# A change to a kernel

A Trainium2 kernel in Tile for eight cores. Each change is traced through the code before it is run; then its result is given, and at the end why.

## The inputs

From the reference program:

~~~python
kernel_name = 'mk_cond_resid_d2_seqx_r4_2562d1'
~~~

The reference program's inputs, by name, type and shape, before any split over the cores:

~~~text
x: bfloat16 [64, 64, 512]
cond_2048: bfloat16 [64, 512]
L0_cond_W_ih: bfloat16 [512, 1536]
L0_cond_W_hh: bfloat16 [512, 1536]
L0_cond_b_ih: bfloat16 [1536]
L0_cond_b_hh: bfloat16 [1536]
L1_cond_ada_w: bfloat16 [512, 3072]
L1_cond_ada_b: bfloat16 [3072]
L1_cond_qkv_w: bfloat16 [512, 6144]
L1_cond_qkv_b: bfloat16 [6144]
L1_cond_out_w: bfloat16 [2048, 512]
L1_cond_out_b: bfloat16 [512]
L1_cond_ffn_w1: bfloat16 [512, 2048]
L1_cond_ffn_b1: bfloat16 [2048]
L1_cond_ffn_w2: bfloat16 [2048, 512]
L1_cond_ffn_b2: bfloat16 [512]
~~~

## The kernel

This version passes the check below.

~~~python
from contextlib import ExitStack
import concourse.bass as bass
import concourse.tile as tile
from concourse import mybir
from concourse.masks import make_identity
F32 = mybir.dt.float32
BF16 = mybir.dt.bfloat16
AF = mybir.ActivationFunctionType
ALU = mybir.AluOpType
AX = mybir.AxisListType
def input_shard_spec():
    ax = ("core_a", "core_b", "hbm")
    return {"x": (ax, None, None), "cond_2048": (ax, None)}
def kernel(tc, ins, outs):
    nc = tc.nc
    P = 128
    x, cond = ins["x"], ins["cond_2048"]
    out = outs[0]
    pe, dve, act, pool_e = nc.tensor, nc.vector, nc.scalar, nc.gpsimd
    act.preload_act_table_set("sigmoid_and_others")
    with ExitStack() as es:
        es.enter_context(tc.block(schedule_with_timeline_sim=True))
        cp = es.enter_context(tc.sbuf_pool(name="const", bufs=1))
        pf = es.enter_context(tc.psum_pool(name="psf", bufs=3))
        qp = es.enter_context(tc.sbuf_pool(name="qk", bufs=1))
        gru_es = ExitStack()
        gp = gru_es.enter_context(tc.sbuf_pool(name="gru", bufs=1))
        sp = gru_es.enter_context(tc.sbuf_pool(name="st", bufs=2))
        wes = ExitStack()
        wp = wes.enter_context(tc.sbuf_pool(name="qkvw", bufs=1, side="right"))
        pp = gru_es.enter_context(tc.psum_pool(name="ps", bufs=1))
        condt = cp.tile([8, 512], BF16, name="condt")
        braw = cp.tile([24, P], BF16, name="braw")
        braw2 = cp.tile([96, P], BF16, name="braw2")
        xt = [gp.tile([P, 512], BF16, name=f"xt{c}") for c in range(4)]
        def xload(c, eng):
            for b in range(8):
                eng.dma_start(out=xt[c][16 * b:16 * b + 16, :], in_=x[b, 16 * c:16 * c + 16, :])
        xload(0, nc.sync)
        nc.scalar.dma_start(out=condt[:], in_=cond[:, :])
        for r0, nm in ((0, "L0_cond_b_ih"), (12, "L0_cond_b_hh")):
            nc.scalar.dma_start(out=braw[r0:r0 + 12, :], in_=ins[nm].rearrange("(a p) -> a p", p=P))
        wih = gp.tile([P, 4, 1536], BF16, name="wih")
        whh = gp.tile([P, 4, 1536], BF16, name="whh")
        def wload(dst, name, eng=nc.sync, cols=None):
            v = ins[name].rearrange("(k p) n -> p k n", p=P)
            for k in range(dst.shape[1]):
                eng.dma_start(out=dst[:, k, :], in_=v[:, k, :] if cols is None else v[:, k, cols])
        wload(wih, "L0_cond_W_ih")
        wload(whh, "L0_cond_W_hh")
        r0 = 0
        for nm, n in (("L1_cond_ada_b", 24), ("L1_cond_qkv_b", 48), ("L1_cond_out_b", 4), ("L1_cond_ffn_b1", 16),
                      ("L1_cond_ffn_b2", 4)):
            nc.sync.dma_start(out=braw2[r0:r0 + n, :], in_=ins[nm].rearrange("(a p) -> a p", p=P))
            r0 += n
        for c in range(1, 4):
            xload(c, nc.sync)
        adaw = [sp.tile([P, 4, 512], BF16, name="adaw") for _ in range(6)]
        for i in range(6):
            wload(adaw[i], "L1_cond_ada_w", cols=slice(i * 512, (i + 1) * 512))
        qkvw = wp.tile([P, 4, 6144], BF16, name="qkvw")
        wload(qkvw, "L1_cond_qkv_w")
        ow = cp.tile([P, 16, 512], BF16, name="ow")
        ow_v = ins["L1_cond_out_w"].rearrange("(k p) n -> p k n", p=P)
        for i in range(4):
            nc.sync.dma_start(out=ow[:, 4 * i:4 * i + 4, :], in_=ow_v[:, 4 * i:4 * i + 4, :])
        ident = cp.tile([P, P], BF16, name="ident")
        make_identity(nc, ident[:])
        ones = cp.tile([P, P], BF16, name="ones")
        pool_e.memset(ones[:], 1.0 / 512)
        onef = cp.tile([P, P], BF16, name="onef")
        pool_e.memset(onef[:], 1.0)
        mhalf = cp.tile([P, 2], F32, name="mhalf")
        pool_e.memset(mhalf[:], -0.5)
        def ftile(shape, dt=F32):
            return pf.tile(shape, dt, name="f")
        xT = cp.tile([P, 4, 8, 64], BF16, name="xT")
        def xtrans(c):
            pt = ftile([P, 4, 8, 16], BF16)
            for k in range(4):
                pe.transpose(pt[:, k].rearrange("p b t -> p (b t)"), xt[c][:, k * P:(k + 1) * P], ident[:])
            (act.copy if c % 2 else dve.tensor_copy)(xT[:, :, :, 16 * c:16 * c + 16], pt[:])
        xtrans(0)
        bias = cp.tile([P, 24], F32, name="bias")
        pt = ftile([P, 24], BF16)
        pe.transpose(pt[:], braw[:], ident[:24, :24])
        dve.tensor_copy(bias[:], pt[:])
        bsum = cp.tile([P, 12], F32, name="bsum")
        dve.tensor_add(bsum[:, 0:8], bias[:, 0:8], bias[:, 12:20])
        dve.tensor_copy(bsum[:, 8:12], bias[:, 8:12])
        H = [sp.tile([P, 2, 8, 2], BF16, name=f"H{i}", bufs=4) for i in range(2)]
        condT = cp.tile([P, 4, 8], BF16, name="condT")
        pt = ftile([P, 4, 8], BF16)
        for k in range(4):
            pe.transpose(pt[:, k], condt[:, k * P:(k + 1) * P], ident[:8, :8])
        for i in range(2):
            dve.tensor_copy(H[i][:, :, :, 1], pt[:, 2 * i:2 * i + 2])
        dve.tensor_copy(condT[:], pt[:])
        GR = [gp.tile([P, 64, 2, 8], BF16, name=f"GR{i}") for i in range(2)]
        GNZ = [gp.tile([P, 64, 48], BF16, name=f"GNZ{i}") for i in range(2)]
        for i in range(2):
            for j in range(2):
                dve.tensor_copy(GNZ[i][:, :, 16 * j:16 * j + 16:2],
                                bias[:, 20 + 2 * i + j:21 + 2 * i + j].unsqueeze(2).to_broadcast([P, 64, 8]))
        def gi(t0, nt):
            ts = slice(t0, t0 + nt)
            for g2 in range(6):
                ps = ftile([P, 2, 8, nt])
                for j in range(2):
                    g = 2 * g2 + j
                    for k in range(4):
                        pe.matmul(ps[:, j], lhsT=wih[:, k, g * P:(g + 1) * P], rhs=xT[:, k, :, ts],
                                  start=(k == 0), stop=(k == 3))
                i = g2 % 2
                if g2 < 2:
                    d = GR[i][:, ts]
                elif g2 < 4:
                    d = GNZ[i][:, ts, 32:48].rearrange("p t (j b) -> p t j b", j=2)
                else:
                    d = GNZ[i][:, ts, 1:32:2].rearrange("p t (j b) -> p t j b", j=2)
                if i == 0:
                    dve.tensor_add(d.rearrange("p t j b -> p j b t"), ps[:],
                                   bsum[:, 2 * g2:2 * g2 + 2].unsqueeze(2).unsqueeze(3).to_broadcast([P, 2, 8, nt]))
                else:
                    for j in range(2):
                        act.activation(d[:, :, j].rearrange("p t b -> p b t"), ps[:, j], AF.Identity,
                                       bias=bsum[:, 2 * g2 + j:2 * g2 + j + 1])
        D0r = [[gp.tile([P, 16, 2], F32, name=f"D0r{i}{h}") for i in range(2)] for h in range(2)]
        D0z = [[gp.tile([P, 16, 2], F32, name=f"D0z{i}{h}") for i in range(2)] for h in range(2)]
        for t_ in D0r[0] + D0z[0] + D0r[1] + D0z[1]:
            pool_e.memset(t_[:], 0.0)
        y = cp.tile([P, 4, 8, 64], BF16, name="y")
        def fl(ap):
            return ap.rearrange("p a b -> p (a b)")
        REP = 4
        def step(t, H):
            hk = [H[k // 2][:, k % 2, :, 1].unsqueeze(1).to_broadcast([P, REP, 8]) for k in range(4)]
            R = [pp.tile([P, REP, 16], F32, name=f"R{i}") for i in range(2)]
            NZ = [pp.tile([P, REP, 48], F32, name=f"NZ{i}") for i in range(2)]
            SS = pp.tile([P, 2, 32], F32, name="SS")
            for i in range(2):
                pe.matmul(R[i][:, 0], lhsT=ident[:], rhs=GR[i][:, t], start=True, stop=False, skip_group_check=True)
                pe.matmul(NZ[i][:, 0], lhsT=ident[:], rhs=GNZ[i][:, t], start=True, stop=False, skip_group_check=True)
            def mm(i, gate, ks):
                for j in range(2):
                    g = gate * 4 + 2 * i + j
                    if gate == 0:
                        o = R[i][:, :, 8 * j:8 * j + 8]
                    elif gate == 2:
                        o = NZ[i][:, 0:REP, 16 * j:16 * j + 16:2]
                    else:
                        o = NZ[i][:, 0:REP, 32 + 8 * j:40 + 8 * j]
                    for k in ks:
                        pe.matmul(o, lhsT=whh[:, k, g * P:(g + 1) * P], rhs=hk[k], start=False, stop=(k == 3),
                                  skip_group_check=True)
            for gate in (0, 2, 1):
                mm(0, gate, (0, 1))
            mm(0, 0, (2, 3))
            mm(0, 2, (2, 3))
            mm(1, 0, (0, 1, 2, 3))
            mm(0, 1, (2, 3))
            mm(1, 2, (0, 1, 2, 3))
            mm(1, 1, (0, 1, 2, 3))
            Hn = []
            for i in range(2):
                dr, dz = D0r[i][t % 2], D0z[i][t % 2]
                S = SS[:, i]
                d1 = sp.tile([P, 16, 2], F32, name=f"d1{i}")
                zt = sp.tile([P, 16], F32, name=f"zt{i}")
                act.activation(dr[:, :, 1], R[i][:, 0], AF.Sigmoid)
                dve.tensor_tensor_scan(S, fl(dr[:]), NZ[i][:, 0, 0:32], 0.0, ALU.mult, ALU.add)
                act.activation(zt[:], NZ[i][:, 0, 32:48], AF.Sigmoid)
                dve.tensor_mul(d1[:, :, 1], zt[:], fl(H[i][:, :, :, 1]))
                act.activation(dz[:, :, 1], NZ[i][:, 0, 32:48], AF.Sigmoid, scale=-1.0)
                act.activation(d1[:, :, 0], SS[:, i, 1:32:2], AF.Tanh)
                h_ = sp.tile([P, 2, 8, 2], BF16, name=f"H{i}", bufs=4)
                dve.tensor_tensor_scan(h_[:].rearrange("p k b c -> p (k b c)"), fl(dz[:]), fl(d1[:]), 0.0, ALU.mult, ALU.add)
                Hn.append(h_)
            for i in range(2):
                pool_e.tensor_add(y[:, 2 * i:2 * i + 2, :, t], xT[:, 2 * i:2 * i + 2, :, t], Hn[i][:, :, :, 1])
            return Hn
        B_ADA, B_QKV, B_OUT, B_F1, B_F2 = 0, 24, 72, 76, 92
        bias2 = cp.tile([P, 96], F32, name="bias2")
        biasb = cp.tile([P, 96], BF16, name="biasb")
        def bias_load():
            pt = ftile([P, 96], BF16)
            pe.transpose(pt[:], braw2[:], ident[:96, :96])
            dve.tensor_copy(bias2[:], pt[:])
            pool_e.tensor_copy(biasb[:], bias2[:])
        ada = cp.tile([P, 24, 8], F32, name="ada")
        def ada_all():
            for i in range(6):
                ps = ftile([P, 4, 8])
                for j in range(4):
                    for k in range(4):
                        pe.matmul(ps[:, j], lhsT=adaw[i][:, k, j * P:(j + 1) * P], rhs=condT[:, k],
                                  start=(k == 0), stop=(k == 3))
                dve.scalar_tensor_tensor(
                    ada[:, 4 * i:4 * i + 4, :], ps[:], 1.0 if i in (1, 4) else 0.0,
                    bias2[:, B_ADA + 4 * i:B_ADA + 4 * i + 4].unsqueeze(2).to_broadcast([P, 4, 8]), ALU.add, ALU.add)
        def layernorm(src, dst, i_sh, b0, nb, nt, pool, fast):
            n = nb * nt
            kw = max(1, 256 // n)
            ps = ftile([P, nb, nt])
            for k in range(4):
                pe.matmul(ps[:], lhsT=ones[:], rhs=src[:, k], start=(k == 0), stop=(k == 3))
            yc = pool.tile([P, 4, nb, nt], BF16, name="yc")
            sq = pool.tile([P, 4, nb, nt], BF16, name="sq")
            eng = dve if fast else pool_e
            for k in range(0, 4, kw):
                kr = slice(k, k + kw)
                dve.tensor_sub(yc[:, kr], src[:, kr], ps[:].unsqueeze(1).to_broadcast([P, kw, nb, nt]))
                eng.tensor_mul(sq[:, kr], yc[:, kr], yc[:, kr])
            yield
            m = (n + P - 1) // P
            p_ = min(n, P)
            ps2 = ftile([p_, m])
            for j in range(m):
                for k in range(4):
                    pe.matmul(ps2[:, j:j + 1], lhsT=sq[:, k].rearrange("p b t -> p (b t)")[:, j * p_:(j + 1) * p_],
                              rhs=ones[:, 0:1], start=(k == 0), stop=(k == 3))
            ve = pool.tile([p_, m], F32, name="ve")
            dve.tensor_scalar(ve[:], ps2[:], 1e-6, None, op0=ALU.add)
            rs = pool.tile([p_, m], F32, name="rs")
            pool_e.tensor_tensor(rs[:], ve[:], mhalf[:p_, 0:m], op=ALU.pow)
            dg = pool.tile([p_, m, p_], BF16, name="dg")
            for j in range(m):
                dve.tensor_scalar(dg[:, j], ident[:p_, :p_], rs[:, j:j + 1], None, op0=ALU.mult)
            yield
            ps3 = ftile([P, nb, nt])
            pf3 = ps3[:].rearrange("p b t -> p (b t)")
            for j in range(m):
                pe.matmul(pf3[:, j * p_:(j + 1) * p_], lhsT=onef[:p_, :], rhs=dg[:, j], start=True, stop=True)
            for k in range(0, 4, kw):
                kr = slice(k, k + kw)
                def mod(i_):
                    return ada[:, 4 * i_ + k:4 * i_ + k + kw, b0:b0 + nb].unsqueeze(3).to_broadcast([P, kw, nb, nt])
                dve.tensor_mul(yc[:, kr], yc[:, kr], ps3[:].unsqueeze(1).to_broadcast([P, kw, nb, nt]))
                e2 = eng if k < 3 else pool_e
                e2.tensor_mul(yc[:, kr], yc[:, kr], mod(i_sh + 1))
                e2.tensor_add(dst[:, kr], yc[:, kr], mod(i_sh))
        x1 = cp.tile([P, 4, 2, 8, 32], BF16, name="x1")
        q = qp.tile([P, 16, 8, 64], BF16, name="q", offset=0)
        kk = qp.tile([P, 16, 8, 64], BF16, name="kk", offset=16384)
        V = [[cp.tile([P, 2048], BF16, name=f"V{u}{g}") for g in range(2)] for u in range(2)]
        def x1ts(t0, nt):
            return x1[:, :, t0 // 32, :, t0 % 32:t0 % 32 + nt]
        def ln1(t0, nt, fast=False):
            for _ in layernorm(y[:, :, :, t0:t0 + nt], x1ts(t0, nt), 0, 0, 8, nt, sp, fast):
                pass
        def qkproj(t0, nt, heads):
            ts = slice(t0, t0 + nt)
            x1v = x1ts(t0, nt)
            hw = 256 // (8 * nt)
            for h0 in heads[::hw]:
                for isk in range(2):
                    ps = ftile([P, hw, 8, nt])
                    for j in range(hw):
                        c = (16 * isk + h0 + j) * P
                        for k in range(4):
                            pe.matmul(ps[:, j], lhsT=qkvw[:, k, c:c + P], rhs=x1v[:, k], start=(k == 0), stop=(k == 3))
                    if isk:
                        act.copy(kk[:, h0:h0 + hw, :, ts], ps[:])
                    else:
                        dve.tensor_add(q[:, h0:h0 + hw, :, ts], ps[:],
                                       bias2[:, B_QKV + h0:B_QKV + h0 + hw].unsqueeze(2).unsqueeze(3)
                                       .to_broadcast([P, hw, 8, nt]))
        def qk(t0, nt):
            ln1(t0, nt)
            qkproj(t0, nt, range(16))
        def vproj(u, g, tail=False):
            w = 512 if tail else 256
            for n in range(2048 // w):
                ps = ftile([P, w])
                for k in range(4):
                    pe.matmul(ps[:], lhsT=x1[:, k, u, 4 * g:4 * g + 4, :].rearrange("p b t -> p (b t)"),
                              rhs=qkvw[:, k, 4096 + n * w:4096 + (n + 1) * w], start=(k == 0), stop=(k == 3))
                (act.copy if tail or n % 2 else dve.tensor_copy)(V[u][g][:, n * w:(n + 1) * w], ps[:])
        gi(0, 16)
        for c in range(4):
            for t in range(16 * c, 16 * c + 16):
                H = step(t, H)
            if c < 3:
                xtrans(c + 1)
                gi(16 * c + 16, 16)
        bias_load()
        ada_all()
        qk(0, 16)
        qk(16, 16)
        vproj(0, 0)
        vproj(0, 1)
        qk(32, 16)
        qk(48, 8)
        obias = cp.tile([P, 4], F32, name="obias")
        pso = ftile([P, 4])
        for d in range(4):
            for h in range(16):
                pe.matmul(pso[:, d:d + 1], lhsT=ow[:, h, d * P:(d + 1) * P], rhs=biasb[:, B_QKV + 32 + h:B_QKV + 33 + h],
                          start=(h == 0), stop=(h == 15))
        dve.tensor_add(obias[:], pso[:], bias2[:, B_OUT:B_OUT + 4])
        ln1(56, 8, True)
        gru_es.close()
        tp = es.enter_context(tc.sbuf_pool(name="tail", bufs=1, reuse_waits="tile"))
        every = [qp.tile([P, 8, 512], BF16, name=f"every{i}", offset=8192 * i) for i in range(4)]
        w1 = tp.tile([P, 4, 2048], BF16, name="w1")
        t2 = es.enter_context(tc.sbuf_pool(name="tail2", bufs=2, reuse_waits="tile"))
        pq = es.enter_context(tc.psum_pool(name="pst", bufs=5, reuse_waits="tile"))
        wload(w1, "L1_cond_ffn_w1")
        def qtile(shape, dt=F32):
            return pq.tile(shape, dt, name="o")
        PT = [tp.tile([P, 8, 2, 128], BF16, name=f"PT{g}") for g in range(2)]
        def softmax(g, hq):
            S = qtile([P, 2, 4, 64])
            for x2 in range(2):
                for b4 in range(4):
                    for h2 in range(2):
                        h = (hq * 2 + x2) * 2 + h2
                        pe.matmul(S[h2 * 64:(h2 + 1) * 64, x2, b4, :], lhsT=q[:, h, 4 * g + b4, :],
                                  rhs=kk[:, h, 4 * g + b4, :], start=True, stop=True)
            Sv = S[:].rearrange("p x b s -> p (x b) s")
            mx = t2.tile([P, 8], F32, name="mx")
            dve.tensor_reduce(mx[:], Sv, AX.X, ALU.max)
            sx = t2.tile([P, 8, 64], F32, name="sx")
            dve.tensor_sub(sx[:], Sv, mx[:].unsqueeze(2).to_broadcast([P, 8, 64]))
            E = t2.tile([P, 8, 64], BF16, name="E", bufs=3)
            act.activation(E[:], sx[:], AF.Exp, scale=128.0 ** -0.5)
            sm = t2.tile([P, 8], F32, name="sm")
            dve.tensor_reduce(sm[:], E[:], AX.X, ALU.add)
            ri = t2.tile([P, 8], F32, name="ri")
            dve.reciprocal(ri[:], sm[:])
            Pn = t2.tile([P, 2, 2, 4, 32], BF16, name="Pn", bufs=3)
            for x2 in range(2):
                pool_e.tensor_mul(Pn[:, x2].rearrange("p u b s -> p b u s"),
                                  E[:, 4 * x2:4 * x2 + 4, :].rearrange("p b (u s) -> p b u s", u=2),
                                  ri[:, 4 * x2:4 * x2 + 4].unsqueeze(2).unsqueeze(3).to_broadcast([P, 4, 2, 32]))
            pt = ftile([P, 2, 2, 128], BF16)
            for x2 in range(2):
                for u in range(2):
                    pe.transpose(pt[:, x2, u], Pn[:, x2, u].rearrange("p b s -> p (b s)"), ident[:])
            act.copy(PT[g][:, 2 * hq:2 * hq + 2], pt[:])
        attnT = [tp.tile([P, 16, 256], BF16, name=f"attnT{g}") for g in range(2)]
        def pv(g):
            for hh in range(2):
                O = [qtile([P, 8, 64]) for _ in range(4)]
                for h8 in range(8):
                    h = hh * 8 + h8
                    for u in range(2):
                        for b4 in range(4):
                            bs = slice(32 * b4, 32 * b4 + 32)
                            pe.matmul(O[b4][:, h8, :], lhsT=V[u][g][bs, h * P:(h + 1) * P],
                                      rhs=PT[g][bs, h // 2, u, (h % 2) * 64:(h % 2) * 64 + 64],
                                      start=(u == 0), stop=(u == 1), tile_position=(32 * b4, 0))
                for b4 in range(4):
                    (act.copy if b4 % 2 else dve.tensor_copy)(
                        attnT[g][:, hh * 8:hh * 8 + 8, b4 * 64:(b4 + 1) * 64], O[b4][:])
        for hq in range(4):
            qkproj(56, 8, range(4 * hq, 4 * hq + 4))
            softmax(0, hq)
        vproj(1, 0, True)
        for hq in range(4):
            softmax(1, hq)
        vproj(1, 1, True)
        wes.close()
        t3 = es.enter_context(tc.sbuf_pool(name="tail3", bufs=1, side="right", reuse_waits="tile"))
        w2 = t3.tile([P, 16, 512], BF16, name="w2")
        mine = [t3.tile([P, 512], BF16, name=f"mine{i}") for i in range(4)]
        w2_v = ins["L1_cond_ffn_w2"].rearrange("(k p) n -> p k n", p=P)
        for i in range(4):
            nc.sync.dma_start(out=w2[:, 4 * i:4 * i + 4, :], in_=w2_v[:, 4 * i:4 * i + 4, :])
        xm = [tp.tile([P, 4, 4, 64], BF16, name=f"xm{g}") for g in range(2)]
        x2 = [tp.tile([P, 4, 4, 64], BF16, name=f"x2{g}") for g in range(2)]
        def gated(dst, ps, bcol, i_, d, b0, nb):
            dve.scalar_tensor_tensor(dst, ps, bcol, ada[:, 4 * i_ + d, b0:b0 + nb].unsqueeze(2).to_broadcast([P, nb, 64]),
                                     ALU.add, ALU.mult)
        def outproj(g):
            for d in range(4):
                ps = ftile([P, 4, 64])
                for h in range(16):
                    pe.matmul(ps[:], lhsT=ow[:, h, d * P:(d + 1) * P], rhs=attnT[g][:, h, :], start=(h == 0), stop=(h == 15))
                tmp = t2.tile([P, 4, 64], F32, name="tmp")
                gated(tmp[:], ps[:], obias[:, d:d + 1], 2, d, 4 * g, 4)
                dve.tensor_add(xm[g][:, d], tmp[:], y[:, d, 4 * g:4 * g + 4, :])
        def ln2(g):
            return layernorm(xm[g][:], x2[g][:], 3, 4 * g, 4, 64, tp, True)
        hT = [None, None]
        def ffn1(g, ms):
            if hT[g] is None:
                hT[g] = t3.tile([P, 16, 256], BF16, name=f"hT{g}")
            for m in ms:
                ps = qtile([P, 256])
                for k in range(4):
                    pe.matmul(ps[:], lhsT=w1[:, k, m * P:(m + 1) * P], rhs=x2[g][:, k].rearrange("p b t -> p (b t)"),
                              start=(k == 0), stop=(k == 3))
                act.activation(hT[g][:, m, :], ps[:], AF.Gelu, bias=bias2[:, B_F1 + m:B_F1 + m + 1])
        ov = out.rearrange("(r i b) t d -> i (b t) r d", r=8, i=4)
        def ffn2(g, j):
            i, b0 = 2 * g + j, 4 * g + 2 * j
            fin = t2.tile([P, 4, 2, 64], BF16, name="fin")
            pt = qtile([P, 4, 128], BF16)
            for d in range(4):
                ps = ftile([P, 2, 64])
                for m in range(16):
                    pe.matmul(ps[:], lhsT=w2[:, m, d * P:(d + 1) * P], rhs=hT[g][:, m, 128 * j:128 * j + 128],
                              start=(m == 0), stop=(m == 15))
                r = t2.tile([P, 2, 64], F32, name="r")
                pool_e.tensor_add(r[:], xm[g][:, d, 2 * j:2 * j + 2], y[:, d, b0:b0 + 2, :])
                tmp = t2.tile([P, 2, 64], F32, name="tmp2")
                gated(tmp[:], ps[:], bias2[:, B_F2 + d:B_F2 + d + 1], 5, d, b0, 2)
                dve.tensor_add(fin[:, d], tmp[:], r[:])
                pe.transpose(pt[:, d], fin[:, d].rearrange("p b t -> p (b t)"), ident[:])
            dve.tensor_copy(mine[i][:], pt[:].rearrange("p d n -> p (d n)"))
            with tc.collective(replica_groups=[list(range(8))], shared_outs=[every[i][:]], sems=1) as cc:
                (recv,) = cc.sems
                cc.remote_dma_broadcast_einops(every[i][:], mine[i][:], remote_sem=recv, repeat="R p f -> S p R f")
                cc.wait_inc(recv, 16, acquire=[every[i][:]])
            nc.sync.dma_start(out=ov[i], in_=every[i][:])
        pv(0)
        outproj(0)
        for _ in ln2(0):
            pass
        pv(1)
        outproj(1)
        n = 0
        for _ in ln2(1):
            ffn1(0, range(n, n + 6))
            n += 6
        ffn1(0, range(n, 16))
        ffn2(0, 0)
        ffn2(0, 1)
        ffn1(1, range(16))
        ffn2(1, 0)
        ffn2(1, 1)
~~~

## The check

Each version is built for the chip and then run in the instruction-level simulator with its race detector on. The run must end, and the outputs must be finite and agree with the reference within bounds. A version can fail by a data race, a semaphore race, a deadlock, NaN or inf, wrong values, a read of memory that it has not written, or a refusal by the build. The simulator fills memory that was never written with NaN and refuses most reads of bytes that still belong to an earlier tile. Tile gives a tile its slot at its first write; tiles of one tag take their slots in the order in which the code first writes them, while other ready work may be reordered; a deadlock over slots is found when the kernel is built. The race detector takes semaphore waits and drains, with what follows from them, as order. Queue order serves between TensorE's matmuls and transposes, except in the row-tile case below; on another engine it does not order a compute instruction's write after an earlier compute instruction's read, whatever the distance. It also counts as data races, when nothing orders them, two engines on one PSUM bank and 32-partition quadrant, reads included; two matmuls from different row tiles of one tiling mode into one bank and quadrant; and two Pool instructions in which different Q7 cores both read or both write the same 16 partitions, the cores being counted from each operand's start partition. A wait on an engine's compute instruction covers its earlier compute instructions. Most reads of SBUF or PSUM bytes last written under another tensor's name are refused, padding included.

## Change 1, to the kernel above

~~~diff
--- before.py
+++ after.py
@@ -21,7 +21,7 @@
     with ExitStack() as es:
         es.enter_context(tc.block(schedule_with_timeline_sim=True))
         cp = es.enter_context(tc.sbuf_pool(name="const", bufs=1))
-        pf = es.enter_context(tc.psum_pool(name="psf", bufs=3))
+        pf = es.enter_context(tc.psum_pool(name="psf", bufs=2))
         qp = es.enter_context(tc.sbuf_pool(name="qk", bufs=1))
         gru_es = ExitStack()
         gp = gru_es.enter_context(tc.sbuf_pool(name="gru", bufs=1))
@@ -34,12 +34,11 @@
         braw2 = cp.tile([96, P], BF16, name="braw2")
         xt = [gp.tile([P, 512], BF16, name=f"xt{c}") for c in range(4)]
         def xload(c, eng):
-            for b in range(8):
-                eng.dma_start(out=xt[c][16 * b:16 * b + 16, :], in_=x[b, 16 * c:16 * c + 16, :])
-        xload(0, nc.sync)
-        nc.scalar.dma_start(out=condt[:], in_=cond[:, :])
+            eng.dma_start(out=xt[c][:], in_=x[:, 16 * c:16 * c + 16, :])
+        xload(0, nc.scalar)
         for r0, nm in ((0, "L0_cond_b_ih"), (12, "L0_cond_b_hh")):
             nc.scalar.dma_start(out=braw[r0:r0 + 12, :], in_=ins[nm].rearrange("(a p) -> a p", p=P))
+        nc.gpsimd.dma_start(out=condt[:], in_=cond[:, :])
         wih = gp.tile([P, 4, 1536], BF16, name="wih")
         whh = gp.tile([P, 4, 1536], BF16, name="whh")
         def wload(dst, name, eng=nc.sync, cols=None):
@@ -48,18 +47,26 @@
                 eng.dma_start(out=dst[:, k, :], in_=v[:, k, :] if cols is None else v[:, k, cols])
         wload(wih, "L0_cond_W_ih")
         wload(whh, "L0_cond_W_hh")
+        xload(1, nc.sync)
+        adaw = [sp.tile([P, 4, 512], BF16, name="adaw") for _ in range(6)]
+        for i in range(2):
+            wload(adaw[i], "L1_cond_ada_w", cols=slice(i * 512, (i + 1) * 512))
         r0 = 0
         for nm, n in (("L1_cond_ada_b", 24), ("L1_cond_qkv_b", 48), ("L1_cond_out_b", 4), ("L1_cond_ffn_b1", 16),
                       ("L1_cond_ffn_b2", 4)):
             nc.sync.dma_start(out=braw2[r0:r0 + n, :], in_=ins[nm].rearrange("(a p) -> a p", p=P))
             r0 += n
-        for c in range(1, 4):
-            xload(c, nc.sync)
-        adaw = [sp.tile([P, 4, 512], BF16, name="adaw") for _ in range(6)]
-        for i in range(6):
+        qkvw = wp.tile([P, 4, 6144], BF16, name="qkvw")
+        qkv_v = ins["L1_cond_qkv_w"].rearrange("(k p) n -> p k n", p=P)
+        def qkvload(c0, n):
+            for k in range(4):
+                nc.sync.dma_start(out=qkvw[:, k, c0:c0 + n], in_=qkv_v[:, k, c0:c0 + n])
+        xload(2, nc.sync)
+        qkvload(0, 4096)
+        xload(3, nc.sync)
+        qkvload(4096, 2048)
+        for i in range(2, 6):
             wload(adaw[i], "L1_cond_ada_w", cols=slice(i * 512, (i + 1) * 512))
-        qkvw = wp.tile([P, 4, 6144], BF16, name="qkvw")
-        wload(qkvw, "L1_cond_qkv_w")
         ow = cp.tile([P, 16, 512], BF16, name="ow")
         ow_v = ins["L1_cond_out_w"].rearrange("(k p) n -> p k n", p=P)
         for i in range(4):
@@ -97,11 +104,12 @@
             dve.tensor_copy(H[i][:, :, :, 1], pt[:, 2 * i:2 * i + 2])
         dve.tensor_copy(condT[:], pt[:])
         GR = [gp.tile([P, 64, 2, 8], BF16, name=f"GR{i}") for i in range(2)]
-        GNZ = [gp.tile([P, 64, 48], BF16, name=f"GNZ{i}") for i in range(2)]
+        GN = [gp.tile([P, 64, 32], BF16, name=f"GN{i}") for i in range(2)]
+        GZ = [gp.tile([P, 64, 2, 8], BF16, name=f"GZ{i}") for i in range(2)]
         for i in range(2):
             for j in range(2):
-                dve.tensor_copy(GNZ[i][:, :, 16 * j:16 * j + 16:2],
-                                bias[:, 20 + 2 * i + j:21 + 2 * i + j].unsqueeze(2).to_broadcast([P, 64, 8]))
+                pool_e.tensor_copy(GN[i][:, :, 16 * j:16 * j + 16:2],
+                                   bias[:, 20 + 2 * i + j:21 + 2 * i + j].unsqueeze(2).to_broadcast([P, 64, 8]))
         def gi(t0, nt):
             ts = slice(t0, t0 + nt)
             for g2 in range(6):
@@ -115,9 +123,9 @@
                 if g2 < 2:
                     d = GR[i][:, ts]
                 elif g2 < 4:
-                    d = GNZ[i][:, ts, 32:48].rearrange("p t (j b) -> p t j b", j=2)
+                    d = GZ[i][:, ts]
                 else:
-                    d = GNZ[i][:, ts, 1:32:2].rearrange("p t (j b) -> p t j b", j=2)
+                    d = GN[i][:, ts, 1:32:2].rearrange("p t (j b) -> p t j b", j=2)
                 if i == 0:
                     dve.tensor_add(d.rearrange("p t j b -> p j b t"), ps[:],
                                    bsum[:, 2 * g2:2 * g2 + 2].unsqueeze(2).unsqueeze(3).to_broadcast([P, 2, 8, nt]))
@@ -136,20 +144,20 @@
         def step(t, H):
             hk = [H[k // 2][:, k % 2, :, 1].unsqueeze(1).to_broadcast([P, REP, 8]) for k in range(4)]
             R = [pp.tile([P, REP, 16], F32, name=f"R{i}") for i in range(2)]
-            NZ = [pp.tile([P, REP, 48], F32, name=f"NZ{i}") for i in range(2)]
-            SS = pp.tile([P, 2, 32], F32, name="SS")
+            N = [pp.tile([P, REP, 32], F32, name=f"N{i}") for i in range(2)]
+            Z = [pp.tile([P, REP, 16], F32, name=f"Z{i}") for i in range(2)]
             for i in range(2):
-                pe.matmul(R[i][:, 0], lhsT=ident[:], rhs=GR[i][:, t], start=True, stop=False, skip_group_check=True)
-                pe.matmul(NZ[i][:, 0], lhsT=ident[:], rhs=GNZ[i][:, t], start=True, stop=False, skip_group_check=True)
+                for d, s_ in ((R, GR), (N, GN), (Z, GZ)):
+                    pe.matmul(d[i][:, 0], lhsT=ident[:], rhs=s_[i][:, t], start=True, stop=False, skip_group_check=True)
             def mm(i, gate, ks):
                 for j in range(2):
                     g = gate * 4 + 2 * i + j
                     if gate == 0:
                         o = R[i][:, :, 8 * j:8 * j + 8]
                     elif gate == 2:
-                        o = NZ[i][:, 0:REP, 16 * j:16 * j + 16:2]
+                        o = N[i][:, :, 16 * j:16 * j + 16:2]
                     else:
-                        o = NZ[i][:, 0:REP, 32 + 8 * j:40 + 8 * j]
+                        o = Z[i][:, :, 8 * j:8 * j + 8]
                     for k in ks:
                         pe.matmul(o, lhsT=whh[:, k, g * P:(g + 1) * P], rhs=hk[k], start=False, stop=(k == 3),
                                   skip_group_check=True)
@@ -164,15 +172,15 @@
             Hn = []
             for i in range(2):
                 dr, dz = D0r[i][t % 2], D0z[i][t % 2]
-                S = SS[:, i]
+                S = sp.tile([P, 32], F32, name=f"S{i}")
                 d1 = sp.tile([P, 16, 2], F32, name=f"d1{i}")
                 zt = sp.tile([P, 16], F32, name=f"zt{i}")
                 act.activation(dr[:, :, 1], R[i][:, 0], AF.Sigmoid)
-                dve.tensor_tensor_scan(S, fl(dr[:]), NZ[i][:, 0, 0:32], 0.0, ALU.mult, ALU.add)
-                act.activation(zt[:], NZ[i][:, 0, 32:48], AF.Sigmoid)
+                dve.tensor_tensor_scan(S[:], fl(dr[:]), N[i][:, 0], 0.0, ALU.mult, ALU.add)
+                act.activation(zt[:], Z[i][:, 0], AF.Sigmoid)
                 dve.tensor_mul(d1[:, :, 1], zt[:], fl(H[i][:, :, :, 1]))
-                act.activation(dz[:, :, 1], NZ[i][:, 0, 32:48], AF.Sigmoid, scale=-1.0)
-                act.activation(d1[:, :, 0], SS[:, i, 1:32:2], AF.Tanh)
+                act.activation(dz[:, :, 1], Z[i][:, 0], AF.Sigmoid, scale=-1.0)
+                act.activation(d1[:, :, 0], S[:, 1:32:2], AF.Tanh)
                 h_ = sp.tile([P, 2, 8, 2], BF16, name=f"H{i}", bufs=4)
                 dve.tensor_tensor_scan(h_[:].rearrange("p k b c -> p (k b c)"), fl(dz[:]), fl(d1[:]), 0.0, ALU.mult, ALU.add)
                 Hn.append(h_)
@@ -198,7 +206,7 @@
                 dve.scalar_tensor_tensor(
                     ada[:, 4 * i:4 * i + 4, :], ps[:], 1.0 if i in (1, 4) else 0.0,
                     bias2[:, B_ADA + 4 * i:B_ADA + 4 * i + 4].unsqueeze(2).to_broadcast([P, 4, 8]), ALU.add, ALU.add)
-        def layernorm(src, dst, i_sh, b0, nb, nt, pool, fast):
+        def layernorm(src, dst, i_sh, b0, nb, nt, pool, fast, ftile=ftile):
             n = nb * nt
             kw = max(1, 256 // n)
             ps = ftile([P, nb, nt])
@@ -268,9 +276,9 @@
         def qk(t0, nt):
             ln1(t0, nt)
             qkproj(t0, nt, range(16))
-        def vproj(u, g, tail=False):
+        def vproj(u, g, tail=False, ns=None):
             w = 512 if tail else 256
-            for n in range(2048 // w):
+            for n in ns or range(2048 // w):
                 ps = ftile([P, w])
                 for k in range(4):
                     pe.matmul(ps[:], lhsT=x1[:, k, u, 4 * g:4 * g + 4, :].rearrange("p b t -> p (b t)"),
@@ -301,14 +309,20 @@
         ln1(56, 8, True)
         gru_es.close()
         tp = es.enter_context(tc.sbuf_pool(name="tail", bufs=1, reuse_waits="tile"))
-        every = [qp.tile([P, 8, 512], BF16, name=f"every{i}", offset=8192 * i) for i in range(4)]
+        every = {b: qp.tile([64 if b > 5 else P, 8, 512], BF16, name=f"every{b}", offset=8192 * i)
+                 for i, b in enumerate((0, 2, 4, 6, 7))}
         w1 = tp.tile([P, 4, 2048], BF16, name="w1")
         t2 = es.enter_context(tc.sbuf_pool(name="tail2", bufs=2, reuse_waits="tile"))
-        pq = es.enter_context(tc.psum_pool(name="pst", bufs=5, reuse_waits="tile"))
+        pq = es.enter_context(tc.psum_pool(name="pst", bufs=1, reuse_waits="tile"))
         wload(w1, "L1_cond_ffn_w1")
         def qtile(shape, dt=F32):
-            return pq.tile(shape, dt, name="o")
+            return pq.tile(shape, dt, name="o", bufs=4)
+        def ttile(shape, dt=BF16):
+            return pq.tile(shape, dt, name="t")
+        def ltile(shape, dt=F32):
+            return pq.tile(shape, dt, name="l")
         PT = [tp.tile([P, 8, 2, 128], BF16, name=f"PT{g}") for g in range(2)]
+        Pns = {}
         def softmax(g, hq):
             S = qtile([P, 2, 4, 64])
             for x2 in range(2):
@@ -328,19 +342,21 @@
             dve.tensor_reduce(sm[:], E[:], AX.X, ALU.add)
             ri = t2.tile([P, 8], F32, name="ri")
             dve.reciprocal(ri[:], sm[:])
-            Pn = t2.tile([P, 2, 2, 4, 32], BF16, name="Pn", bufs=3)
+            Pn = Pns[g, hq] = t2.tile([P, 2, 2, 4, 32], BF16, name="Pn", bufs=4)
             for x2 in range(2):
                 pool_e.tensor_mul(Pn[:, x2].rearrange("p u b s -> p b u s"),
                                   E[:, 4 * x2:4 * x2 + 4, :].rearrange("p b (u s) -> p b u s", u=2),
                                   ri[:, 4 * x2:4 * x2 + 4].unsqueeze(2).unsqueeze(3).to_broadcast([P, 4, 2, 32]))
-            pt = ftile([P, 2, 2, 128], BF16)
+        def probsT(g, hq):
+            Pn = Pns.pop((g, hq))
+            pt = ttile([P, 2, 2, 128])
             for x2 in range(2):
                 for u in range(2):
                     pe.transpose(pt[:, x2, u], Pn[:, x2, u].rearrange("p b s -> p (b s)"), ident[:])
             act.copy(PT[g][:, 2 * hq:2 * hq + 2], pt[:])
         attnT = [tp.tile([P, 16, 256], BF16, name=f"attnT{g}") for g in range(2)]
-        def pv(g):
-            for hh in range(2):
+        def pv(g, hhs=(0, 1)):
+            for hh in hhs:
                 O = [qtile([P, 8, 64]) for _ in range(4)]
                 for h8 in range(8):
                     h = hh * 8 + h8
@@ -353,17 +369,23 @@
                 for b4 in range(4):
                     (act.copy if b4 % 2 else dve.tensor_copy)(
                         attnT[g][:, hh * 8:hh * 8 + 8, b4 * 64:(b4 + 1) * 64], O[b4][:])
-        for hq in range(4):
-            qkproj(56, 8, range(4 * hq, 4 * hq + 4))
-            softmax(0, hq)
-        vproj(1, 0, True)
-        for hq in range(4):
-            softmax(1, hq)
-        vproj(1, 1, True)
+        seq = [(g, hq) for g in range(2) for hq in range(4)]
+        for i, (g, hq) in enumerate(seq):
+            if g == 0:
+                qkproj(56, 8, range(4 * hq, 4 * hq + 4))
+            softmax(g, hq)
+            if i >= 2:
+                probsT(*seq[i - 2])
+            if i >= 4:
+                vproj(1, i // 2 - 2, True, (2 * (i % 2), 2 * (i % 2) + 1))
+            if i == 5:
+                pv(0, (0,))
+        probsT(1, 2)
+        pv(0, (1,))
+        probsT(1, 3)
         wes.close()
         t3 = es.enter_context(tc.sbuf_pool(name="tail3", bufs=1, side="right", reuse_waits="tile"))
         w2 = t3.tile([P, 16, 512], BF16, name="w2")
-        mine = [t3.tile([P, 512], BF16, name=f"mine{i}") for i in range(4)]
         w2_v = ins["L1_cond_ffn_w2"].rearrange("(k p) n -> p k n", p=P)
         for i in range(4):
             nc.sync.dma_start(out=w2[:, 4 * i:4 * i + 4, :], in_=w2_v[:, 4 * i:4 * i + 4, :])
@@ -381,52 +403,73 @@
                 gated(tmp[:], ps[:], obias[:, d:d + 1], 2, d, 4 * g, 4)
                 dve.tensor_add(xm[g][:, d], tmp[:], y[:, d, 4 * g:4 * g + 4, :])
         def ln2(g):
-            return layernorm(xm[g][:], x2[g][:], 3, 4 * g, 4, 64, tp, True)
-        hT = [None, None]
-        def ffn1(g, ms):
-            if hT[g] is None:
-                hT[g] = t3.tile([P, 16, 256], BF16, name=f"hT{g}")
-            for m in ms:
-                ps = qtile([P, 256])
-                for k in range(4):
-                    pe.matmul(ps[:], lhsT=w1[:, k, m * P:(m + 1) * P], rhs=x2[g][:, k].rearrange("p b t -> p (b t)"),
-                              start=(k == 0), stop=(k == 3))
-                act.activation(hT[g][:, m, :], ps[:], AF.Gelu, bias=bias2[:, B_F1 + m:B_F1 + m + 1])
-        ov = out.rearrange("(r i b) t d -> i (b t) r d", r=8, i=4)
-        def ffn2(g, j):
-            i, b0 = 2 * g + j, 4 * g + 2 * j
-            fin = t2.tile([P, 4, 2, 64], BF16, name="fin")
-            pt = qtile([P, 4, 128], BF16)
+            return layernorm(xm[g][:], x2[g][:], 3, 4 * g, 4, 64, tp, True, ltile)
+        hTs = {}
+        def ffn1(b0, nb, ms=range(16)):
+            g, n = b0 // 4, nb * 64
+            if b0 not in hTs:
+                hTs[b0] = t3.tile([P, 16, n], BF16, name=f"hT{b0}")
+            hT = hTs[b0]
+            mg = 8 if nb == 1 else 1
+            xs = x2[g][:, :, b0 % 4:b0 % 4 + nb, :].rearrange("p k b t -> p k (b t)")
+            for m0 in ms[::mg]:
+                ps = qtile([P, mg, n])
+                if mg > 1:
+                    pe.matmul(ps[:], lhsT=ident[:], rhs=biasb[:, B_F1 + m0:B_F1 + m0 + mg].unsqueeze(2).to_broadcast([P, mg, n]),
+                              start=True, stop=False, skip_group_check=True)
+                for j in range(mg):
+                    m = m0 + j
+                    for k in range(4):
+                        pe.matmul(ps[:, j], lhsT=w1[:, k, m * P:(m + 1) * P], rhs=xs[:, k],
+                                  start=(mg == 1 and k == 0), stop=(k == 3), skip_group_check=mg > 1)
+                if mg > 1:
+                    act.activation(hT[:, m0:m0 + mg, :], ps[:], AF.Gelu)
+                else:
+                    act.activation(hT[:, m0, :], ps[:, 0], AF.Gelu, bias=bias2[:, B_F1 + m0:B_F1 + m0 + 1])
+        def ffn2(bh, b0, nb):
+            g, n = b0 // 4, nb * 64
+            hT = hTs[bh]
+            c0 = (b0 - bh) * 64
+            fin = t2.tile([P, 4, nb, 64], BF16, name="fin")
+            pt = ttile([n, 4, 128])
             for d in range(4):
-                ps = ftile([P, 2, 64])
+                ps = ftile([P, nb, 64])
                 for m in range(16):
-                    pe.matmul(ps[:], lhsT=w2[:, m, d * P:(d + 1) * P], rhs=hT[g][:, m, 128 * j:128 * j + 128],
+                    pe.matmul(ps[:], lhsT=w2[:, m, d * P:(d + 1) * P], rhs=hT[:, m, c0:c0 + n],
                               start=(m == 0), stop=(m == 15))
-                r = t2.tile([P, 2, 64], F32, name="r")
-                pool_e.tensor_add(r[:], xm[g][:, d, 2 * j:2 * j + 2], y[:, d, b0:b0 + 2, :])
-                tmp = t2.tile([P, 2, 64], F32, name="tmp2")
-                gated(tmp[:], ps[:], bias2[:, B_F2 + d:B_F2 + d + 1], 5, d, b0, 2)
+                r = t2.tile([P, nb, 64], F32, name="r")
+                pool_e.tensor_add(r[:], xm[g][:, d, b0 % 4:b0 % 4 + nb], y[:, d, b0:b0 + nb, :])
+                tmp = t2.tile([P, nb, 64], F32, name="tmp2")
+                gated(tmp[:], ps[:], bias2[:, B_F2 + d:B_F2 + d + 1], 5, d, b0, nb)
                 dve.tensor_add(fin[:, d], tmp[:], r[:])
                 pe.transpose(pt[:, d], fin[:, d].rearrange("p b t -> p (b t)"), ident[:])
-            dve.tensor_copy(mine[i][:], pt[:].rearrange("p d n -> p (d n)"))
-            with tc.collective(replica_groups=[list(range(8))], shared_outs=[every[i][:]], sems=1) as cc:
+            mine = t3.tile([n, 512], BF16, name=f"mine{b0}")
+            dve.tensor_copy(mine[:], pt[:].rearrange("p d n -> p (d n)"))
+            ev = every[b0]
+            with tc.collective(replica_groups=[list(range(8))], shared_outs=[ev[:]], sems=1) as cc:
                 (recv,) = cc.sems
-                cc.remote_dma_broadcast_einops(every[i][:], mine[i][:], remote_sem=recv, repeat="R p f -> S p R f")
-                cc.wait_inc(recv, 16, acquire=[every[i][:]])
-            nc.sync.dma_start(out=ov[i], in_=every[i][:])
-        pv(0)
+                cc.remote_dma_broadcast_einops(ev[:], mine[:], remote_sem=recv, repeat="R p f -> S p R f")
+                cc.wait_inc(recv, 16, acquire=[ev[:]])
+            ov = out.rearrange("(r b) t d -> r (b t) d", r=8)[:, b0 * 64:b0 * 64 + n, :]
+            nc.sync.dma_start(out=ov.rearrange("r n d -> n r d"), in_=ev[:])
         outproj(0)
-        for _ in ln2(0):
-            pass
-        pv(1)
+        l0 = ln2(0)
+        pv(1, (0,))
+        next(l0)
+        pv(1, (1,))
+        next(l0)
         outproj(1)
-        n = 0
-        for _ in ln2(1):
-            ffn1(0, range(n, n + 6))
-            n += 6
-        ffn1(0, range(n, 16))
-        ffn2(0, 0)
-        ffn2(0, 1)
-        ffn1(1, range(16))
-        ffn2(1, 0)
-        ffn2(1, 1)
+        next(l0, None)
+        l1 = ln2(1)
+        ffn1(0, 4, range(0, 4))
+        next(l1)
+        ffn1(0, 4, range(4, 8))
+        next(l1)
+        ffn1(0, 4, range(8, 12))
+        next(l1, None)
+        ffn1(0, 4, range(12, 16))
+        ffn2(0, 0, 2)
+        ffn2(0, 2, 2)
+        for b0, nb in ((4, 2), (6, 1), (7, 1)):
+            ffn1(b0, nb)
+            ffn2(b0, b0, nb)
~~~

### Trace

1. The hunks in order.
   - `psf` goes from 3 to 2 PSUM slots.
   - `xload` becomes one DMA per `xt[c]`, chunk 0 on the scalar queue. `condt` moves to gpsimd.
   - The sync queue is reordered: `adaw[0..1]`, `braw2`, `qkvw` in column parts, then `adaw[2..5]`, `ow`.
   - `GNZ` splits into `GN` and `GZ`, with the bias fill on Pool. PSUM `NZ` splits into `N` and `Z`, and PSUM `SS` becomes SBUF `S0`/`S1`.
   - `layernorm` takes an `ftile` argument and `vproj` takes `ns`.
   - `every` becomes five tiles keyed 0, 2, 4, 6, 7, two of them with 64 partitions. `pst` gets tags `o` (4), `t` (1) and `l` (1).
   - `softmax` splits off `probsT`, and `Pn` gets 4 buffers. `pv` takes `hhs`. A pipelined loop replaces the three serial ones.
   - `ffn1`/`ffn2` take batch ranges. `mine` moves into `ffn2`, and the output view changes.

2. PSUM banks. In the recurrence `ps` holds R0, R1, N0, N1, Z0, Z1 with `bufs=1`, six banks, and `psf` two: 8. In the tail `o` 4 + `t` 1 + `l` 1 + `psf` 2 = 8. The largest tiles are `[P,512]` F32 and `[P,8,64]` F32, 2048 bytes, one bank each. This fits exactly.

3. Can two `psf` slots deadlock? Each user fills one tile and evacuates it before asking for the next: `gi`, `ada_all`, `qkproj`, `vproj`, `outproj`. `layernorm` holds `ps` only up to `tensor_sub`, and no PSUM tile spans a `yield`. `ffn2` uses `ps` from `psf` and `pt` from `t`. No cycle.

4. `xload`: the destination is `[128,512]`, the source `[8,16,512]`. Both hold 65,536 elements, and row 16*b+t of the destination is x[b, 16c+t], as the eight old DMAs had it. Does the builder accept differing shapes? The printed lines do not settle it. The SBUF side is plain, with partitions in dim 0, so the Trainium skill's warning about later dims stepping partitions (DMA: Bandwidth & Descriptors) does not apply to the pattern as written. A residual build risk remains.

5. Sync queue. `adaw` has two slots. `adaw[2]` waits for `ada_all` i=0, which needs `adaw[0]`, `condT` and `bias2`. `bias2` comes from `braw2`, loaded ahead. `qkvw` and all `xt` are also ahead. `ow` is first read at `obias`, after `ada_all`. `qkvload(0,4096)` and `(4096,2048)` cover 6144 columns for each of four k. No cycle and no gap.

6. Recurrence. `R[i][:,0]`, `N[i][:,0]` and `Z[i][:,0]` each get an identity matmul with `start=True`, each alone in its bank. Later matmuls with `start=False` add in row 0 and overwrite in rows 1..3, where the bits are clear. Only row 0 is read. N's even columns hold bias plus Whh·h, its odd columns the input term. The scan gives the even value at 2m, since D0r is 0 there, and r*even + odd at 2m+1. Then `S[:, 1:32:2]` is read, all written. t=0, t=31 and t=63 differ only in `t % 2` for D0. `S` has two slots, and Tile orders DVE write against ACT read. R and Z are read by ACT, N by DVE, in separate banks.

7. `GN` even elements are written by Pool from `bias` in SBUF, odd ones by DVE or ACT in `gi`: all 32 per t are written before the identity matmul of that t. Pool touches no PSUM. All Pool operands start at partition 0, so the Q7 cores own equal ranges.

8. SBUF space. `every7` sits at 32768..40960, so `qk` grows from 32768 to 40960.
   - const, small tiles rounded to 32 bytes: 1024+512+16384+768+32+4096+96+64+64+4096+384+192+768+4096+16384+32 = 48992.
   - With qk: 89952.
   - Early phase: gru 4096+24576+4096+12288+1024 = 46080; st about 14700; qkvw 49152. About 199900.
   - Tail beside qkvw: tail 16384+8192+16384+4096+4096+2048+2048+64+512 = 53824; tail2 64+4096+3072+128+4096+2048+2048+1024+1024 = 17600; qkvw 49152. Total 210528.
   - About 208 KiB is usable, so about 2,300 bytes remain. It fits, narrowly.
   - After `wes.close()`, t3 is w2 16384, hT 8192+4096+2048+2048, mine 4×1024 plus the third name's size: five names, 5120 in all; 37888, below 49152.

9. Pipelined loop.
   - i=0,1: no `probsT`. i=2: seq[0]. i=7: seq[5]. Then (1,2) and (1,3). At most three `Pn` are live against 4 slots.
   - `vproj`: i=4 gives g=0 chunks 0,1; i=5 g=0 chunks 2,3; i=6 g=1 chunks 0,1; i=7 g=1 chunks 2,3. `V[1][*]` is complete, and `ns` is never an empty tuple.
   - `pv(0,(0,))` at i=5 reads PT[0] pairs 0..3, that is hq 0,1, transposed at i=2,3. It reads V[1][0], whose last chunk is traced just before it. `pv(0,(1,))` reads hq 2,3, done at i=4,5.
   - `pv(1,(0,))` comes after all probsT.

10. Tag `o`: four O tiles take all four slots at `h8=0`. Earlier S tiles are freed by DVE's `tensor_sub`, which depends on nothing in `pv`. Row tiles b4 write separate banks. Does a later S or ffn tile meet a row-tiled write in the same bank? The slot is released by the copy out of `O[b4]`, which waited for those matmuls.

11. `ln2` generators: l0 runs its three parts before `l1` first advances, so `yc`, `sq`, `dg` and `l` with one slot each are taken in trace order. `outproj(1)` finishes xm[1] before l1 reads it. `next(l0, None)` completes x2[0] before `ffn1(0, 4, ...)`.

12. `ffn1`. For n=256 or 128, mg=1: `start` at k=0, bias in the activation. For nb=1: identity times broadcast `biasb` with `start=True` writes all 512 columns and sets their bits. Then 32 matmuls with `start=False` add. PSUM page: bits clear per bank and 32-partition quadrant written, here all four, and no other `start` falls in that bank meanwhile. `ms[::8]` gives 0 and 8. The bias is a bf16 input, so `biasb` holds it without loss. `biasb` was written in `bias_load`.

13. `ffn2`. Calls (0,0,2), (0,2,2), (4,4,2), (6,6,1), (7,7,1) cover batches 0..7 once. `c0` is 0, 128, 0, 0, 0. `pt [n,4,128]` matches the transpose of `[128,n]`. `every` has each of the five keys with n partitions. The new view picks rows b0*64..+n of rank r, the same element as the old `(r i b)` view with batch 2i+b.

14. Collective with 64 partitions: is 16 still the right count for `wait_inc(recv, 16`? The sender count and semaphore are unchanged. The builder's rule for the remote increments is not printed. `every0`..`every6` overlay q and kk, whose last readers (softmax) precede; `every7` overlays nothing.

15. Correction to step 8's wording: `mine` has five names, 0, 2, 4, 6, 7, each 1024 bytes, and 37888 stands.

16. Weighing. No ordering or value fault was found. What remains is possible build refusal: the unequal DMA shapes in `xload` and the margin of about 2,300 bytes, then the 64-partition collective. The riskiest new access is `pv(0, (0,))` inside the loop, closed by `probsT(*seq[i - 2])` and `vproj(1, i // 2 - 2, ...)` traced before it. The forecast is a pass.

Verdict before the run: it passes the check (chance of passing: 80 in 100).

### Result

The version passed the check.

## Why change 1 passed

A near version read memory that it had not written, or went out of bounds:

~~~text
concourse.bass_interp.WorkerFailure: Worker process crashed during simulation: 1 (exit code 1), 2 (exit code 1), 3 (exit code 1), 4 (exit code 1), 5 (exit code 1), 6 (exit code 1), 7 (exit code 1), 8 (exit code 1)
Worker 1 raised ValueError: xt0_120: access pattern [[8192, 8], [1, 8192]] at element offset 0, with 2-byte elements, spans bytes [0, 16384) of each partition, counted from the tensor's first byte there, but the tensor's bytes there are [0, 1024). On trn2 a run past the end does not wrap into the next partition: it lands on whatever is allocated after the tensor in the same one. Keep the access inside the tensor, or allocate one tensor that covers the whole range
[cut]
~~~

From that version to this one:

~~~diff
--- before.py
+++ after.py
@@ -35,5 +35,5 @@
         xt = [gp.tile([P, 512], BF16, name=f"xt{c}") for c in range(4)]
         def xload(c, eng):
-            eng.dma_start(out=xt[c][:].rearrange("(b t) d -> b t d", b=8), in_=x[:, 16 * c:16 * c + 16, :])
+            eng.dma_start(out=xt[c][:], in_=x[:, 16 * c:16 * c + 16, :])
         xload(0, nc.scalar)
         for r0, nm in ((0, "L0_cond_b_ih"), (12, "L0_cond_b_hh")):
~~~

The likeliest break was the chunk load, now one DMA per chunk. The destination in `eng.dma_start(out=xt[c][:], in_=x[:, 16 * c:16 * c + 16, :])` keeps 128 partitions in dim 0 with 512 elements behind each, so the write stays in bytes [0, 1024) of every partition. The source gives 8 × 16 × 512 = 65,536 elements, as many as 128 × 512, and walks them in order, so partition 16b + t receives x[b, 16c + t], as the eight old DMAs had it.

The near version differs only in this line. It viewed the tile as `rearrange("(b t) d -> b t d", b=8)`, which leaves 8 in dim 0 and makes t a later dim. The message shows the result on `xt0_120`: `[[8192, 8], [1, 8192]]`, where 16 × 512 = 8192 elements, or 16384 bytes, run along one partition whose tensor has 1024. The deciding rule is that an SBUF operand takes its partitions from dim 0 alone. The Trainium skill states it in "SBUF — State Buffer" and, for DMAs, in "DMA: Bandwidth & Descriptors"; the message says the same of the run past the end.

The other risks close too: eight PSUM banks in each phase, `probsT` and `vproj` issued before the `pv` that reads them, and identity matmuls as the only `start=True` in their banks.

On a chip. No chip run of this version is shown, and a pass in the simulator leaves that open.

The trace in hindsight. The forecast was right. Step 4 decided it: it matched 65,536 elements on both sides and saw that the SBUF side keeps the partitions in dim 0. Its open doubt, whether the builder takes unequal shapes, is settled by the run, as are the narrow space margin of step 8 and step 14's doubt over the 64-partition collective, which rested on unprinted builder rules. The wait of 16 is 8 senders times 2.

Step 14 holds in "`every0`..`every6` overlay q and kk": by offset, `every0` and `every2` (0 to 16384) lie over `q`, `every4` and `every6` (16384 to 32768) over `kk`. These details are false, none of which touches the verdict. Step 1 counts three serial loops where the old code has two `for hq in range(4)` loops, with `vproj` calls after each. Step 6 says that the `start=False` matmuls overwrite rows 1..3; only the first into each column there does, and the later ones add, because the first set the bits.

To carry over. When several DMAs into a partition-blocked SBUF tile are merged into one, check that the SBUF side keeps all its partitions in dim 0 and that any blocking stands on the DRAM side, with equal element order.
